# A change to a kernel

A Trainium2 kernel in raw Bass. Each change is traced through the code before it is run; then its result is given, and at the end why.

## The inputs

The reference program's inputs, by name, type and shape:

~~~text
x: float32 [8, 512, 256]
ctx_1024: float32 [8, 512, 256]
mask_Bx16xSxS2_ff0: float32 [8, 16, 512, 512]
L0_attn_Wq_amp: float32 [256, 256]
L0_attn_Wk_amp: float32 [256, 256]
L0_attn_Wq_phi: float32 [256, 256]
L0_attn_Wk_phi: float32 [256, 256]
L0_attn_Wv: float32 [256, 256]
L0_attn_Wo: float32 [256, 256]
L0_attn_score_log_scale: float32 [16]
L0_xattn_W_q: float32 [256, 512]
L0_xattn_W_k: float32 [256, 512]
L0_xattn_W_v: float32 [256, 256]
L0_xattn_W_o: float32 [256, 256]
L0_xattn_lambda_q1: float32 [16, 16]
L0_xattn_lambda_k1: float32 [16, 16]
L0_xattn_lambda_q2: float32 [16, 16]
L0_xattn_lambda_k2: float32 [16, 16]
L0_xattn_rms_scale: float32 [16]
L0_ffn_w_router: float32 [256]
L0_ffn_w_block: float32 [256, 256]
~~~

## The kernel

This version passes the check below. Parts that the changes do not touch are left out, as marked.

~~~python
import numpy as np
from contextlib import ExitStack
import concourse.bass as bass
from concourse import mybir
P = 128
B, S, D, H = 8, 512, 256, 16
DH = D // H
TB = S // P
DC = D // P
F = 2 * DH
TERMS = P // F
VW = DH + 1
HALF = H // 2
BANK = 512
# ... lines 15 to 22 left out
QUADS1, QUADS2 = H // 4, H // 2
GROUPS1, GROUPS2 = 5, 8
G1, G2 = QUADS1 * GROUPS1, QUADS2 * GROUPS2
G = G1 + G2
SLOTS = 7
assert G % SLOTS == 0
SETS = QUADS1 + 2 * QUADS2
def self_place(r, kb):
    p, odd = divmod(r, 2)
    bank, off = [[(0, 0), (1, 0), (2, 0), (1, 384)], [(3, 0), (4, 0), (2, 256), (4, 384)]][odd][kb]
    return 5 * p + bank, off, S - kb * P
# ... lines 34 to 60 stand in the diff
    + [(("attT2", c), ("attT2_sb", c), "X") for c in range(DC)]
    + [(("o1T", 2), ("att1", 2), "S")]
    + [(("wo2", p), ("y2", p), "X") for p in range(2)]
    + [(("o1T", 3), ("att1", 3), "S"), (("k2", 0, 0), ("k2_split", 0), "S")]
# ... lines 65 to 80 stand in the diff
    xT_in=1, x_in=1, ctx_in=1, mask_in0=H, mask_in1=H, out_st=1,
    misc_full=0, scores=G, exps=G, causal=QUADS1 * 10, pv=SETS, oT_sb=QUADS1 + QUADS2, mask_seen=2 * H,
    abs_x=TB, exp_x=TB, ln_x=TB, softplus=TB, v1_sb=TB, sq1=TB, ss1=TB, rs_ln=1, rs=1, rs_scaled=1, amp_n=TB,
    tanh=TB, sin=TB, abs_t=TB, cos=TB, w_cos=TB, w_sin=TB, hi1=4 * TB, lo1=4 * TB, dup1=6 * TB,
    q1_stacked=2 * TB, k1_stacked=2 * TB, den1=QUADS1, rden1=QUADS1, att1=QUADS1,
    attT1_sb=DC, y1=2, stats1=TB, aggr1=TB, ln1_var=1, ln1_rstd=1, x1=TB, x1T_sb=DC,
    k2_hi=2 * TB, k2_split=2 * TB, k2_dup=4 * TB, v2_sb=TB, q2_hi=2 * TB, q2_split=2 * TB, q2_dup=2 * TB,
    q2_stacked=2 * TB, k2_stacked=4 * TB, o2_sb=QUADS2, rden2=1, rden2_lam=1, o2_norm=1, o2_diff=1, o2_sq=1, o2_ms=1,
    rms_ln=1, rms_r=1, att2=1, attT2_sb=DC, y2=2, stats2=TB, aggr2=TB, ln2_var=1, ln2_rstd=1, x2=TB, x2T_sb=DC,
    route=TB, srow_sb=2, gt=2 * TB - 1, eq=TB, cnt_sum=1, rank=1, sel=1, keep=1, half_sel=1,
    h_sb=2, h_sq=1, h_w=1, h_u=1, h_tanh=1, h_g=1, h_gs=TB, y3=TB, stats3=TB, aggr3=TB, ln3_var=1, ln3_rstd=1, out=TB,
# ... lines 92 to 113 left out
    k2_split=TB, q2_split=TB, q2_stacked=TB, k2_stacked=2 * TB, o2_sb=0, rden2=0, rden2_lam=0, o2_norm=0, o2_diff=0,
# ... lines 115 to 124 left out
        number, self.bank, self.claims = {}, {}, {}
        last = {} if wraps is None else {n % 2: (*u[1], u[2], wraps) for n, u in enumerate(uses[-2:])}
        for n, (use, event, side) in enumerate(uses):
# ... lines 128 to 139 left out
        self.it, self.reg, self.off = it, reg, off
    def at(self, n, const=0):
        return self.off * n + const if self.reg is None else self.reg * n + (self.off * n + const)
# ... lines 143 to 146 left out
        self.b0 = Batch(self, reg, B - 1 if order is LAST else 0)
        self.b1 = self.b0 if exact else Batch(self, reg, 0 if order is FIRST else 1)
        self.per = PER_EXACT if exact else PER
def build(nc, t):
    f32, f16, i32 = mybir.dt.float32, mybir.dt.float16, mybir.dt.int32
    ALU, ACT, AX = mybir.AluOpType, mybir.ActivationFunctionType, mybir.AxisListType
    with ExitStack() as ctx:
# ... lines 154 to 157 left out
        sem = {e: ctx.enter_context(nc.semaphore(e)) for e in (*PER, *ROUND, "s_k", "s_q", "c_k", "c_q", "above", "flag_sum", "flag_pe", "flag")}
# ... lines 159 to 164 left out
        w_v2, w_o2, w_ffn = sb("w_v2", [DC, D]), sb("w_o2", [DC, D]), sb("w_ffn", [DC, D])
# ... lines 166 to 173 left out
        xT, x_tok, ctxT = sb("xT", [DC, S]), sb("x_tok", [TB, D]), sb("ctxT", [DC, S])
# ... lines 175 to 182 left out
        vals1, vals2 = sb("vals1", [TB, H, VW]), sb("vals2", [TB, H, VW])
        ex = sb("ex", [SLOTS, 2 * BANK])
# ... lines 185 to 187 left out
        den1, rden1 = sb("den1", [QUADS1, TB, 4]), sb("rden1", [TB, 4])
        att1, att2, att_T = sb("att1", [TB, D]), sb("att2", [TB, D]), sb("att_T", [DC, S])
        x1, x2 = sb("x1", [TB, D]), sb("x2", [TB, D])
        xT2 = sb("xT2", [DC, S])
# ... lines 192 to 196 left out
        ok_t = small[:, S:S + 2 * TB * H]
# ... lines 198 to 204 left out
        flat = lambda a: a.rearrange("p a b -> p (a b)")
        psS = [ps("psS0", 2 * BANK), ps("psS1", 2 * BANK)]
        psO = [ps("psO0", BANK), ps("psO1", BANK)]
        psM = [ps("psM0", BANK), ps("psM1", BANK)]
        def nth(b, event, k=0):
# ... lines 210 to 218 left out
        def bank(b, use):
            return psM[b.it.order.bank[use]]
        def bank16(b, use):
            return bank(b, use)[:, :].bitcast(f16)
        def filled(b, use):
            o = b.it.order
            n = o.base + o.number[use] + 1
            return sem["misc_full"], n if b.it.reg is None else b.it.reg * o.len + n
# ... lines 227 to 231 left out
        def nth_in_round(i, event, k=0):
# ... lines 233 to 244 left out
        nothing = lambda *a: None
# ... lines 246 to 251 left out
        JK = NC4 * S
# ... lines 253 to 265 left out
        def _(sp_):
# ... lines 267 to 292 left out
            def load_ctx(b):
                n = b.at(1)
                sp_.wait_ge(*nth(b, "k2_split", -1))
                sp_.wait_ge(*nth(b, "v2_sb", -1))
                sp_.dma_start(ctxT[:], t["ctxT"][n].rearrange("(c p) s -> p c s", p=P)).then_inc(sem["ctx_in"], 16)
# ... lines 298 to 301 left out
            def load_mask(b, batch, n):
                rows = t["mask"][batch, n // 2].rearrange("(p a) k -> p (a k)", p=P)
# ... lines 304 to 320 stand in the diff
                def mask_round(i, c, qb, r):
                    sp_.wait_ge(*nth_in_round(i, "c_z", -1))
# ... lines 323 to 429 left out
        def _(act):
# ... lines 431 to 453 left out
                                         ).then_inc(sem["exps"], 1)
# ... lines 455 to 467 left out
                nc.scalar.activation(tt[:, a, :], bank(b, ("amp", a))[:, :], ACT.Abs).then_inc(sem["abs_x"], 1)
# ... lines 469 to 472 left out
            def phases(b):
# ... lines 474 to 477 left out
                    nc.scalar.activation(tt[:, a, :], bank(b, ("phi", a))[:, :], ACT.Tanh).then_inc(sem["tanh"], 1)
# ... lines 479 to 488 left out
            def amplitude_rs(b):
                rsqrt(b, flat(rs[:]), flat(ss[:]), 1.0 / DH, SELF_EPS, ("ss1", TB - 1), "rs_ln", "rs")
            def rms(b):
                rsqrt(b, flat(ms2), flat(ms2), 1.0 / DH, RMS_EPS, ("o2_ms", 0), "rms_ln", "rms_r")
            def gelu(b):
                act.wait_ge(*nth(b, "h_sb", 1))
                nc.scalar.activation(g_t, h_t, ACT.Square).then_inc(sem["h_sq"], 1)
                table("sin_tanh")
# ... lines 497 to 524 stand in the diff
                    log_part(b, a)
# ... lines 526 to 531 stand in the diff
            run(act, body)
            if_needed(act, again)
        @block.vector
        def _(dve):
# ... lines 536 to 556 left out
            def scan_mask(b, n):
                dve.wait_ge(*nth(b, f"mask_in{n % 2}", n // 2))
                if n == 0:
                    dve.wait_ge(*nth(b, "bad_max", -1))
                v.tensor_scalar(mask_t[:, n % 2, :], mask_t[:, n % 2, :], 0.0, 0.0, ALU.not_equal, ALU.max,
                                accum_out=mask_bad[:, n:n + 1]).then_inc(sem["mask_seen"], 1)
            def layer_norm_stats(b, a, src, ready, n):
                dve.wait_ge(*nth(b, *ready))
                v.bn_stats(st6[:, n - 1, a, :], src).then_inc(sem[f"stats{n}"], 1)
                dve.wait_ge(*nth(b, f"stats{n}", a))
                hold(dve)
                v.bn_aggr(mv[:, n - 1, a, :], st6[:, n - 1, a, :]).then_inc(sem[f"aggr{n}"], 1)
            def normalise(b, a, dst, src, n, event):
                dve.wait_ge(*nth(b, f"ln{n}_rstd"))
                v.tensor_scalar(dst, src, mv[:, n - 1, a, 0:1], rstd[:, n - 1, a:a + 1], ALU.subtract, ALU.mult
                                ).then_inc(sem[event], 1)
            def heads(half):
                return slice(half * HALF, (half + 1) * HALF)
            def stack(b, use, event, k, dst, scale=None):
                dve.wait_ge(*filled(b, use))
                src = bank16(b, use).rearrange("p (h c) -> p h c", h=HALF)
                if scale is None:
                    v.tensor_copy(dst, src).then_inc(sem[event], 1)
                else:
                    v.tensor_scalar(dst, src, scale, None, ALU.mult).then_inc(sem[event], 1)
            def softplus(b, a):
                dve.wait_ge(*filled(b, ("amp", a)))
                dve.wait_ge(*nth(b, "ln_x", a))
                if a == 0:
# ... lines 586 to 596 stand in the diff
                                ).then_inc(sem["ss1"], 1)
            def scale_rs(b):
                dve.wait_ge(*nth(b, "rs"))
                v.tensor_tensor(rs[:, :, 0:H], rs[:, :, 0:H], head_scale[:].unsqueeze(1).broadcast_to((P, TB, H)),
                                ALU.mult).then_inc(sem["rs_scaled"], 1)
            def split_self(b, half, a):
# ... lines 603 to 605 left out
                def parts(qk):
                    c = qk * D + half * (HALF * DH)
                    src = work[:, 1:3, a, c:c + HALF * DH].rearrange("p w (h d) -> p w h d", d=DH)
                    dst = s[:, qk * HALF:(qk + 1) * HALF].rearrange("p h t (w d) -> p t w h d", w=2)
# ... lines 610 to 618 left out
                v.tensor_copy(s[:, 0:HALF, 1:3, :], s[:, 0:HALF, 0:4:3, :]).then_inc(sem["dup1"], 1)
                dve.wait_ge(*nth(b, "lo1", 2 * n + 1))
                v.tensor_copy(s[:, HALF:, 1, :], s[:, HALF:, 3, :]).then_inc(sem["dup1"], 1)
                v.tensor_copy(s[:, HALF:, 2, :], s[:, HALF:, 0, :]).then_inc(sem["dup1"], 1)
            def stack_self(b, half, a):
                cs = slice(a * P, (a + 1) * P)
                stack(b, ("qT1", half, a), "q1_stacked", half * TB + a, q_st[:, heads(half), cs])
                stack(b, ("kT1", half, a), "k1_stacked", half * TB + a, k_st[:, 0, heads(half), cs])
# ... lines 627 to 632 left out
                v.tensor_tensor(s[:, HALF:, 3, :], src, s[:, HALF:, 0, :], ALU.subtract).then_inc(sem["k2_split"], 1)
# ... lines 634 to 636 left out
            def stack_k2(b, half, a):
                for j in range(2):
                    stack(b, ("kT2", half, a), "k2_stacked", 2 * (half * TB + a) + j,
                          k_st[:, j, heads(half), a * P:(a + 1) * P], half_mask[:, j:j + 1])
# ... lines 641 to 646 left out
                v.tensor_tensor(s[:, 0:HALF, 3, :], src, s[:, 0:HALF, 0, :], ALU.subtract).then_inc(sem["q2_split"], 1)
                dve.wait_ge(*nth(b, "q2_split", n))
                v.tensor_copy(s[:, 0:HALF, 1:3, :], s[:, 0:HALF, 0:4:3, :]).then_inc(sem["q2_dup"], 1)
            def stack_q2(b, half, a):
                stack(b, ("qT2", half, a), "q2_stacked", half * TB + a, q_st[:, heads(half), a * P:(a + 1) * P])
            def evacuate_oT(b, quad):
                dve.wait_ge(*nth(b, "pv", quad if quad < QUADS1 else QUADS1 + 2 * (quad - QUADS1) + 1))
                v.tensor_copy(oT[:, quad % 2, :], psO[quad % 2][:, :]).then_inc(sem["oT_sb"], 1)
# ... lines 655 to 659 left out
                v.tensor_copy(den1[:, q], o[:, :, :, DH]).then_inc(sem["den1"], 1)
# ... lines 661 to 665 left out
                                ).then_inc(sem["att1"], 1)
            def cross_output(b, q):
                dve.wait_ge(*filled(b, ("o2T", q)))
                v.tensor_copy(o2[:, :, 4 * q:4 * q + 4, :],
                              bank(b, ("o2T", q)).rearrange("p (a r c) -> p a r c", a=TB, r=4)[:, :, :, 0:DH + 1]
                              ).then_inc(sem["o2_sb"], 1)
# ... lines 672 to 709 left out
            def to_sbuf(b, name, event, dst):
                for c in range(DC):
                    dve.wait_ge(*filled(b, (name, c)))
                    v.tensor_copy(dst[:, c, :], bank(b, (name, c))[:, :]).then_inc(sem[event], 1)
            def add_residual(b, name, event, dst, residual):
                for p in range(2):
                    dve.wait_ge(*filled(b, (name, p)))
                    v.tensor_tensor(flat(dst[:, 2 * p:2 * p + 2, :]), bank(b, (name, p))[:, :],
                                    flat(residual[:, 2 * p:2 * p + 2, :]), ALU.add).then_inc(sem[event], 1)
            def route_scores(b):
                for a in range(TB):
                    dve.wait_ge(*nth(b, "x2", a))
                    if a:
# ... lines 723 to 729 stand in the diff
                    v.tensor_copy(srow[:, p * 2 * P:(p + 1) * 2 * P], bank(b, ("srow", p))[:, 0:2 * P]
                                  ).then_inc(sem["srow_sb"], 1)
            def hidden(b):
                for p in range(2):
                    dve.wait_ge(*filled(b, ("ffn", p)))
                    v.tensor_copy(h_t[:, p, :], bank(b, ("ffn", p))[:, :]).then_inc(sem["h_sb"], 1)
            def gelu_argument(b):
                dve.wait_ge(*nth(b, "h_sq"))
                v.tensor_scalar(g_t, g_t, GELU_A, 1.0, ALU.mult, ALU.add).then_inc(sem["h_w"], 1)
                dve.wait_ge(*nth(b, "h_w"))
                v.tensor_tensor(u_t, g_t, h_t, ALU.mult).then_inc(sem["h_u"], 1)
            def rank_tokens(b):
                dve.wait_ge(*nth(b, "srow_sb", 1))
# ... lines 743 to 765 left out
            def output(b):
# ... lines 767 to 777 left out
                for a in range(TB):
                    layer_norm_stats(b, a, y[:, a, :], ("y3", a), 3)
                for a in range(TB):
# ... lines 781 to 813 stand in the diff
                if x:
                    evacuate_oT(b0, QUADS1 + QUADS2 - 1)
                    cross_output(b0, QUADS2 - 1)
# ... lines 817 to 832 left out
                if x:
                    mean_squares(b0)
                    rms_norm(b0)
                    to_sbuf(b0, "attT2", "attT2_sb", att_T)
                if s:
                    evacuate_oT(b1, 2)
# ... lines 839 to 890 stand in the diff
            dve.wait_ge(sem["bad_acc"], B)
            v.tensor_scalar(ok_sum[:], ok_sum[:], float(B * TB * 3 * H), None, ALU.not_equal).then_inc(sem["flag_sum"], 1)
# ... lines 893 to 896 left out
            v.tensor_scalar(flag_f[0:1, :], psO[0][0:1, 0:1], FLAGS_FROM, None, ALU.is_gt).then_inc(sem["flag_sum"], 1)
            dve.wait_ge(sem["flag_sum"], 4)
            v.tensor_copy(flag_i[0:1, :], flag_f[0:1, :]).then_inc(sem["flag"], 1)
            def stack32(b, use, event, k0, parts):
                dve.wait_ge(*filled(b, use))
                a = use[2]
                src = bank(b, use).rearrange("p (c s) -> p c s", c=NC4)
                for j, part in enumerate(parts):
                    dst = part[:, 0:JK].rearrange("p (c s) -> p c s", c=NC4)[:, :, a * P:(a + 1) * P]
# ... lines 906 to 960 left out
            def again(it):
                b = it.b1
                for a in range(TB):
                    softplus(b, a)
                for a in range(TB):
                    sum_squares(b, a)
                scale_rs(b)
                for a in range(TB):
                    dve.wait_ge(*nth(b, "w_sin", a))
                    for w, event, cols in ((tt, "wk_cos", slice(0, DH)), (sn, "wk_sin", slice(DH, F))):
                        v.tensor_copy(wk[:, :, cols], w[:, a, :].rearrange("p (g d) -> p g d", d=DH)
                                      ).then_inc(sem[event], 1)
                    stack32(b, ("qT1", 0, a), "q1_stacked", a, [q32])
# ... lines 974 to 995 stand in the diff
                rounds(dve, b, cross_chunk, cross_block, cross_round)
# ... lines 997 to 1000 left out
                for a in range(TB):
                    layer_norm_stats(b, a, y[:, a, :], ("y2", a // 2), 2)
# ... lines 1003 to 1009 stand in the diff
                rank_tokens(b)
# ... lines 1011 to 1013 left out
        def _(pe):
            mm = nc.tensor.matmul
            def claim(b, use, waited=None):
# ... lines 1017 to 1020 left out
                event, k, side, crossing = last
# ... lines 1022 to 1033 left out
            def project_block(b, use, srcT, a, w, width, w0=0):
                claim(b, use)
                project(b, use, srcT[:, :, a * P:(a + 1) * P], w, width, w0=w0)
# ... lines 1037 to 1041 left out
            def token_to_feature(b, name, src):
                for c in range(DC):
                    claim(b, (name, c))
                    transpose_blocks(b, (name, c), [src[:, a, c * P:(c + 1) * P] for a in range(TB)], ident[:])
            def out_project(b, name, srcT, w, waited):
                pe.wait_ge(*nth(b, waited, DC - 1))
                for p in range(2):
                    claim(b, (name, p), waited)
# ... lines 1050 to 1072 stand in the diff
            def k2_job(b, half, a):
                pe.wait_ge(*nth(b, "k2_dup", 2 * (half * TB + a) + 1))
                staged(b, "kT2", half, a, 1)
            def project_k2(b, half, a):
                if half == 0 and a == 0:
                    pe.wait_ge(*nth(b, "ctx_in"))
                project_block(b, ("k2", half, a), ctxT, a, w_k2, D, w0=half * D)
            def project_q2(b, half, a):
                project_block(b, ("q2", half, a), xT2, a, w_q2, D, w0=half * D)
            def scores_ready(b, g):
                pe.wait_ge(*nth(b, "exps", g - 2))
            def untranspose(b, use, quad):
                pe.wait_ge(*nth(b, "oT_sb", quad))
                claim(b, use)
                transpose_blocks(b, use, [oT[:, quad % 2, a * P:(a + 1) * P] for a in range(TB)], ident[:])
            def self_scores(b, q, groups):
                blocks = [[] for _ in range(2 * GROUPS1)]
# ... lines 1090 to 1093 left out
                for g in groups:
# ... lines 1095 to 1100 left out
                    for half in range(2):
                        for r, kb, off, w in blocks[2 * g + half]:
                            h = 4 * q + r
                            i = mm(psS[n % 2][:, half * BANK + off:half * BANK + off + w],
                                   k_st[:, 0, h, kb * P:(kb + 1) * P], q_st[:, h, kb * P:S], start=True, stop=True,
                                   skip_group_check=True)
                    i.then_inc(sem["scores"], 1)
            def self_values(b, q):
# ... lines 1109 to 1112 left out
                for kb in range(TB):
                    for r in range(4):
# ... lines 1115 to 1117 left out
                        i = mm(psO[q % 2][32 * r:32 * r + VW, kb * P:S], vals1[:, kb, 4 * q + r, :],
                               ex[:, (q * GROUPS1 + g) % SLOTS, c:c + w], start=(kb == 0), stop=(kb == TB - 1),
                               skip_group_check=True)
                i.then_inc(sem["pv"], 1)
            def cross_group(b, n):
                q, rest = divmod(n - G1, GROUPS2)
                pair, stream = divmod(rest, 4)
                h, j = 2 * q + stream // 2, stream % 2
                if rest == 0 and q % (QUADS2 // 2) == 0:
                    half = q // (QUADS2 // 2)
                    pe.wait_ge(*nth(b, "q2_stacked", half * TB + TB - 1))
                    pe.wait_ge(*nth(b, "k2_stacked", 2 * (half * TB + TB) - 1))
                scores_ready(b, n)
                for half in range(2):
                    kb = 2 * pair + half
# ... lines 1133 to 1153 stand in the diff
                    if p == 0:
                        pe.wait_ge(*nth(b, "route", TB - 1))
                    transpose_blocks(b, ("srow", p), [route[:, a:a + 1].broadcast_to((P, P))
                                                      for a in range(2 * p, 2 * p + 2)], ident[:])
            pe.wait_ge(const_in, 16 * N_CONST)
            pe.wait_ge(pool_const, POOL_CONST)
# ... lines 1160 to 1188 stand in the diff
                    untranspose(b0, ("o2T", QUADS2 - 1), QUADS1 + QUADS2 - 1)
                if s:
# ... lines 1191 to 1214 left out
                if s:
# ... lines 1216 to 1218 left out
                    pe.wait_ge(*nth(b1, "att1", QUADS1 - 1))
                    token_to_feature(b1, "attT1", att1)
                    k2_job(b1, 0, 0)
# ... lines 1222 to 1246 stand in the diff
            def transpose32(b, a, n):
                for name, h0 in (("qT" + n, 0), ("kT" + n, H)):
# ... lines 1249 to 1269 left out
            def cross_round(i, c, qb, r):
# ... lines 1271 to 1274 left out
                ins.then_inc(sem["c_scores"], 1)
                exact_values(i, c, r, "c", vals2)
# ... lines 1277 to 1284 stand in the diff
                    transpose32(b, a, "1")
                pe.wait_ge(*nth(b, "k1_stacked", TB - 1))
                pe.wait_ge(*nth(b, "v1_sb", TB - 1))
                rounds(pe, b, nothing, lambda bq, c, qb: pe.wait_ge(sem["s_q"], bq + 1), self_round)
                pe.wait_ge(sem["s_out"], b.reg * (H * TB) + H * TB)
# ... lines 1290 to 1294 left out
                for a in range(TB):
# ... lines 1296 to 1298 left out
                    pe.wait_ge(*nth(b, "q2_split", a))
                    transpose32(b, a, "2")
                pe.wait_ge(*nth(b, "k2_stacked", 2 * TB - 1))
                rounds(pe, b, nothing, lambda bq, c, qb: pe.wait_ge(sem["c_q"], bq + 1), cross_round)
                pe.wait_ge(*nth(b, "att2"))
                token_to_feature(b, "attT2", att2)
                out_project(b, "wo2", att_T, w_o2, "attT2_sb")
# ... lines 1306 to 1312 stand in the diff
           L0_xattn_lambda_q1, L0_xattn_lambda_k1, L0_xattn_lambda_q2, L0_xattn_lambda_k2, L0_xattn_rms_scale,
           L0_ffn_w_router, L0_ffn_w_block):
# ... lines 1315 to 1340 left out
~~~

## The check

Each version is built for the chip and then run in the instruction-level simulator with its race detector on. The run must end, and the outputs must be finite and agree with the reference within bounds. A version can fail by a data race, a semaphore race, a deadlock, NaN or inf, wrong values, a read of memory that it has not written, or a refusal by the build. The simulator fills memory that was never written with NaN and refuses most reads of bytes that still belong to an earlier tile.

## Change 1, to the kernel above

~~~diff
--- before.py
+++ after.py
@@ -34,27 +34,45 @@
 def set_of(g):
     return g // GROUPS1 if g < G1 else QUADS1 + (g - G1) // 4
 STEPS = 2 * QUADS2
-def step_uses(m):
+CUT = TB
+AMP_STEP = CUT + 1
+PHI_STEP = AMP_STEP + TB + 1
+JOB_STEP = STEPS - TB
+def late_uses(m):
     uses = []
-    if m and m % 2 == 0:
-        uses += [(("o2T", m // 2 - 1), ("o2_sb", m // 2 - 1), "X")]
-    if 1 <= m <= TB:
-        a = m - 1
-        uses += [(("qT2", 1, a), ("q2_stacked", TB + a), "X"), (("kT2", 1, a), ("k2_stacked", 2 * (TB + a) + 1), "X")]
-    if m < TB:
-        uses += [(("k2", 1, m), ("k2_split", TB + m), "X"), (("q2", 1, m), ("q2_split", TB + m), "X")]
-    if TB <= m < 2 * TB:
-        uses += [(("amp", m - TB), ("softplus", m - TB), "S"), (("v1", m - TB), ("v1_sb", m - TB), "S")]
+    if m % 2:
+        uses += [(("o2T", (m - 3) // 2), ("o2_sb", (m - 3) // 2), "X")]
+    if AMP_STEP <= m < AMP_STEP + TB:
+        a = m - AMP_STEP
+        uses += [(("amp", a), ("softplus", a), "S"), (("v1", a), ("v1_sb", a), "S")]
     if m == PHI_STEP:
-        uses += [(("phi", a), ("tanh", a), "S") for a in range(TB)]
-    if m >= STEPS - TB:
-        uses += job_uses(0, m - STEPS + TB)
+        uses += [(("phi", a), ("tanh", a), "S") for a in range(2)]
+    if m == PHI_STEP + 1:
+        uses += [(("phi", a), ("tanh", a), "S") for a in range(2, TB)]
+    if m >= JOB_STEP:
+        uses += job_uses(0, m - JOB_STEP)
     return uses
 def job_uses(half, a):
     return [(("qT1", half, a), ("q1_stacked", half * TB + a), "S"), (("kT1", half, a), ("k1_stacked", half * TB + a), "S")]
-PHI_STEP = 9
+def early_uses(m):
+    uses = []
+    if m == 3:
+        uses += [(("o2T", 0), ("o2_sb", 0), "S")]
+    if m:
+        uses += [(("qT2", 1, m - 1), ("q2_stacked", TB + m - 1), "S")]
+    uses += [(("k2", 1, m), ("k2_split", TB + m), "S")]
+    if m:
+        uses += [(("kT2", 1, m - 1), ("k2_stacked", 2 * (TB + m - 1) + 1), "S")]
+    uses += [(("q2", 1, m), ("q2_split", TB + m), "S")]
+    if m == 0:
+        uses += [(("x2T", c), ("x2T_sb", c), "X") for c in range(DC)]
+    if m == 1:
+        uses += [(("srow", p), ("srow_sb", p), "X") for p in range(2)]
+    if m == 2:
+        uses += [(("ffn", p), ("h_sb", p), "X") for p in range(2)]
+    return uses
 LOOP_USES = (
-    [u for m in range(STEPS) for u in step_uses(m)]
+    [u for m in range(CUT, STEPS) for u in late_uses(m)]
     + [(("o2T", QUADS2 - 1), ("o2_sb", QUADS2 - 1), "X")] + job_uses(1, 0)
     + [(("o1T", 0), ("att1", 0), "S")] + [u for a in range(1, TB) for u in job_uses(1, a)]
     + [(("o1T", 1), ("att1", 1), "S")]
@@ -65,16 +83,17 @@
     + [(("attT1", c), ("attT1_sb", c), "S") for c in range(DC)]
     + [(("kT2", 0, 0), ("k2_stacked", 1), "S"), (("k2", 0, 1), ("k2_split", 1), "S")]
     + [(("wo1", p), ("y1", p), "S") for p in range(2)]
-    + [(("kT2", 0, 1), ("k2_stacked", 3), "S")]
-    + [(("x2T", c), ("x2T_sb", c), "X") for c in range(DC)]
-    + [(("srow", p), ("srow_sb", p), "X") for p in range(2)]
-    + [(("ffn", p), ("h_sb", p), "X") for p in range(2)]
-    + [u for a in (2, 3) for u in ((("k2", 0, a), ("k2_split", a), "S"), (("kT2", 0, a), ("k2_stacked", 2 * a + 1), "S"))]
+    + [(("kT2", 0, 1), ("k2_stacked", 3), "S"), (("k2", 0, 2), ("k2_split", 2), "S")]
+    + [(("v2", a), ("v2_sb", a), "S") for a in range(TB)]
+    + [(("kT2", 0, 2), ("k2_stacked", 5), "S"), (("k2", 0, 3), ("k2_split", 3), "S")]
     + [(("x1T", c), ("x1T_sb", c), "S") for c in range(DC)]
-    + [(("v2", a), ("v2_sb", a), "S") for a in range(TB)]
+    + [(("kT2", 0, 3), ("k2_stacked", 7), "S")]
     + [(("q2", 0, 0), ("q2_split", 0), "S")]
-    + [u for a in range(1, TB) for u in ((("q2", 0, a), ("q2_split", a), "S"), (("qT2", 0, a - 1), ("q2_stacked", a - 1), "S"))]
+    + [u for a in range(1, TB) for u in (
+        (("q2", 0, a), ("q2_split", a), "S"), (("qT2", 0, a - 1), ("q2_stacked", a - 1), "S"))]
     + [(("qT2", 0, TB - 1), ("q2_stacked", TB - 1), "S")]
+    + [u for m in range(CUT) for u in early_uses(m)]
+    + [(("qT2", 1, TB - 1), ("q2_stacked", 2 * TB - 1), "S"), (("kT2", 1, TB - 1), ("k2_stacked", 4 * TB - 1), "S")]
 )
 assert len(LOOP_USES) % 2 == 0 and {u[2] for u in LOOP_USES[-2:]} == {"S"}
 PER = dict(
@@ -304,17 +323,14 @@
                 sp_.wait_ge(*nth(b, "mask_seen", n - 2))
                 sp_.dma_start(mask_t[:, n % 2, :], rows[:, (n % 2) * 2 * S:(n % 2 + 1) * 2 * S]
                               ).then_inc(sem[f"mask_in{n % 2}"], 16)
-            CTX_TILE = 10
             def body(it):
                 if it.s:
                     load_x(it.b1)
-                    if not it.x:
-                        load_ctx(it.b1)
-                batch = it.b0.at(1)
-                for n in range(2 * H if it.x else 0):
-                    if n == CTX_TILE and it.s:
-                        load_ctx(it.b1)
-                    load_mask(it.b0, batch, n)
+                    load_ctx(it.b1)
+                for n in range(2 * CUT, 2 * H if it.x else 0):
+                    load_mask(it.b0, it.b0.at(1), n)
+                for n in range(2 * CUT if it.s else 0):
+                    load_mask(it.b1, it.b1.at(1), n)
                 if it.x:
                     store(it.b0)
             def again(it):
@@ -497,28 +513,41 @@
                 act.wait_ge(*nth(b, "h_u", 0))
                 nc.scalar.activation(u_t, u_t, ACT.Tanh, scale=GELU_C).then_inc(sem["h_tanh"], 1)
                 table("exp_ln")
+            def to_sbuf(b, name, event, dst):
+                for c in range(DC):
+                    act.wait_ge(*filled(b, (name, c)))
+                    nc.scalar.activation(dst[:, c, :], bank(b, (name, c))[:, :], ACT.Copy).then_inc(sem[event], 1)
+            def cross_values(b):
+                for a in range(TB):
+                    act.wait_ge(*filled(b, ("v2", a)))
+                    nc.scalar.activation(vals2[:, a, :, 0:DH], bank(b, ("v2", a))[:, 0:D].rearrange(
+                        "p (h d) -> p h d", d=DH), ACT.Copy).then_inc(sem["v2_sb"], 1)
             def body(it):
+                x, s, b0, b1 = it.x, it.s, it.b0, it.b1
                 cross_scale = DH ** -0.5
-                for m in range(STEPS):
+                for m in range(CUT, STEPS):
                     g = G1 + 4 * m
-                    if it.x:
-                        exps(it.b0, range(g, g + 2), cross_scale)
-                    if it.s and TB < m <= 2 * TB:
-                        log_part(it.b1, m - TB - 1)
-                    if it.x:
-                        exps(it.b0, range(g + 2, g + 4), cross_scale)
-                    if it.s and m == PHI_STEP:
-                        phases(it.b1)
-                    if it.s and m == PHI_STEP + 1:
-                        amplitude_rs(it.b1)
-                if it.s:
-                    exps(it.b1, range(3 * GROUPS1), 1.0)
-                if it.x:
-                    rms(it.b0)
-                if it.s:
-                    exps(it.b1, range(3 * GROUPS1, G1), 1.0)
-                if it.x:
-                    gelu(it.b0)
+                    if x:
+                        exps(b0, range(g, g + 2), cross_scale)
+                    if s and AMP_STEP < m <= AMP_STEP + TB:
+                        log_part(b1, m - AMP_STEP - 1)
+                    if x:
+                        exps(b0, range(g + 2, g + 4), cross_scale)
+                    if s and m == PHI_STEP:
+                        amplitude_rs(b1)
+                        phases(b1)
+                if s:
+                    exps(b1, range(3 * GROUPS1), 1.0)
+                if x:
+                    rms(b0)
+                if s:
+                    exps(b1, range(3 * GROUPS1, G1), 1.0)
+                    to_sbuf(b1, "attT1", "attT1_sb", att_T)
+                    cross_values(b1)
+                    to_sbuf(b1, "x1T", "x1T_sb", xT2)
+                    exps(b1, range(G1, G1 + 4 * CUT), cross_scale)
+                if x:
+                    gelu(b0)
             def again(it):
                 b = it.b1
                 for a in range(TB):
@@ -526,6 +555,9 @@
                 phases(b)
                 amplitude_rs(b)
                 rounds(act, b, nothing, nothing, self_exp)
+                to_sbuf(b, "attT1", "attT1_sb", att_T)
+                to_sbuf(b, "x1T", "x1T_sb", xT2)
+                cross_values(b)
                 rounds(act, b, nothing, nothing, cross_exp)
                 rms(b)
                 gelu(b)
@@ -586,11 +618,9 @@
                     dve.wait_ge(*nth(b, "y3", -1 if b.it.exact else -1 - TB))
                 v.scalar_tensor_tensor(sp[:, a, :], bank(b, ("amp", a))[:, :], 0.0, tt[:, a, :], ALU.max, ALU.add
                                        ).then_inc(sem["softplus"], 1)
-                values(b, a, "v1", vals1)
-            def values(b, a, name, vals):
-                dve.wait_ge(*filled(b, (name, a)))
-                v.tensor_copy(vals[:, a, :, 0:DH], bank(b, (name, a))[:, 0:D].rearrange("p (h d) -> p h d", d=DH)
-                              ).then_inc(sem[name + "_sb"], 1)
+                dve.wait_ge(*filled(b, ("v1", a)))
+                v.tensor_copy(vals1[:, a, :, 0:DH], bank(b, ("v1", a))[:, 0:D].rearrange("p (h d) -> p h d", d=DH)
+                              ).then_inc(sem["v1_sb"], 1)
             def sum_squares(b, a):
                 dve.wait_ge(*nth(b, "sq1", a))
                 v.tensor_reduce(ss[:, a, :], sn[:, a, :].rearrange("p (g d) -> p g d", d=DH), AX.X, ALU.add
@@ -723,7 +753,7 @@
                         dve.wait_ge(*nth(b, "route", a - 1))
                     v.scalar_tensor_tensor(junk[:, 0:D], x2[:, a, :], 1.0, w_route[:], ALU.mult, ALU.mult,
                                            accum_out=route[:, a:a + 1]).then_inc(sem["route"], 1)
-            srow = att_T[:, 0, :]
+            srow = flat(att1[:])[:, 0:S]
             def row_of_scores(b):
                 for p in range(2):
                     dve.wait_ge(*filled(b, ("srow", p)))
@@ -781,33 +811,26 @@
                     normalise(b, a, y[:, a, :], y[:, a, :], 3, "out")
             def body(it):
                 x, s, b0, b1 = it.x, it.s, it.b0, it.b1
-                for m in range(STEPS):
-                    if x and m and m % 2 == 0:
-                        evacuate_oT(b0, QUADS1 + m // 2 - 1)
+                for m in range(CUT, STEPS):
+                    if x and m % 2:
+                        cross_output(b0, (m - 3) // 2)
+                    if s and AMP_STEP < m <= AMP_STEP + TB:
+                        softplus(b1, m - AMP_STEP - 1)
+                    if s and AMP_STEP + 2 <= m < AMP_STEP + 2 + TB:
+                        sum_squares(b1, m - AMP_STEP - 2)
+                    if s and m == PHI_STEP + 1:
+                        scale_rs(b1)
+                    if s and m == JOB_STEP:
+                        split_self(b1, 0, 0)
+                        split_self(b1, 0, 1)
+                    if s and m > JOB_STEP:
+                        a = m - JOB_STEP - 1
+                        stack_self(b1, 0, a)
+                        split_self(b1, (a + 2) // TB, (a + 2) % TB)
                     if x:
                         scan_mask(b0, 2 * m)
-                    if s and TB < m <= 2 * TB:
-                        softplus(b1, m - TB - 1)
-                    if s and TB + 2 <= m < 2 * TB + 2:
-                        sum_squares(b1, m - TB - 2)
-                    if s and m == PHI_STEP + 2:
-                        scale_rs(b1)
-                    if s and m == STEPS - TB:
-                        split_self(b1, 0, 0)
-                        split_self(b1, 0, 1)
-                    if s and m > STEPS - TB:
-                        a = m - (STEPS - TB) - 1
-                        stack_self(b1, 0, a)
-                        split_self(b1, (a + 2) // TB, (a + 2) % TB)
-                    if x and m and m % 2 == 0:
-                        cross_output(b0, m // 2 - 1)
-                    if x and 1 <= m <= TB:
-                        stack_q2(b0, 1, m - 1)
-                        stack_k2(b0, 1, m - 1)
-                    if x and m < TB:
-                        split_k2(b0, 1, m)
-                        split_q2(b0, 1, m)
-                    if x:
+                        if m % 2 == 0:
+                            evacuate_oT(b0, QUADS1 + m // 2 - 1)
                         scan_mask(b0, 2 * m + 1)
                 if s:
                     stack_self(b1, 0, TB - 1)
@@ -839,52 +862,67 @@
                     self_output(b1, 2)
                 if x:
                     add_residual(b0, "wo2", "y2", y, x1)
-                    for a in range(TB):
-                        layer_norm_stats(b0, a, y[:, a, :], ("y2", a // 2), 2)
                 if s:
                     evacuate_oT(b1, 3)
                     self_output(b1, 3)
                     split_k2(b1, 0, 0)
-                    to_sbuf(b1, "attT1", "attT1_sb", att_T)
-                    check_den(b1, 0, den1[:].rearrange("p q a r -> p (q a r)"), ok_t[:, 0:H * TB])
                 if x:
                     for a in range(TB):
-                        normalise(b0, a, x2[:, a, :], y[:, a, :], 2, "x2")
-                if s:
+                        layer_norm_stats(b0, a, y[:, a, :], ("y2", a // 2), 2)
+                if s:
+                    check_den(b1, 0, den1[:].rearrange("p q a r -> p (q a r)"), ok_t[:, 0:H * TB])
                     stack_k2(b1, 0, 0)
                     split_k2(b1, 0, 1)
-                if x:
-                    route_scores(b0)
-                if s:
                     dve.wait_ge(*nth(b1, "x_in"))
                     add_residual(b1, "wo1", "y1", x_tok, x_tok)
                     for a in range(TB):
                         layer_norm_stats(b1, a, x_tok[:, a, :], ("y1", a // 2), 1)
                     stack_k2(b1, 0, 1)
-                if x:
-                    to_sbuf(b0, "x2T", "x2T_sb", xT2)
-                    row_of_scores(b0)
-                    hidden(b0)
-                if s:
                     for a in range(TB):
                         normalise(b1, a, x1[:, a, :], x_tok[:, a, :], 1, "x1")
                     split_k2(b1, 0, 2)
                     stack_k2(b1, 0, 2)
                     split_k2(b1, 0, 3)
                 if x:
-                    gelu_argument(b0)
+                    for a in range(TB):
+                        normalise(b0, a, x2[:, a, :], y[:, a, :], 2, "x2")
                 if s:
                     stack_k2(b1, 0, 3)
-                    to_sbuf(b1, "x1T", "x1T_sb", xT2)
-                    for a in range(TB):
-                        values(b1, a, "v2", vals2)
                     split_q2(b1, 0, 0)
                     for a in range(1, TB):
                         split_q2(b1, 0, a)
                         stack_q2(b1, 0, a - 1)
                     stack_q2(b1, 0, TB - 1)
                 if x:
-                    rank_tokens(b0)
+                    route_scores(b0)
+                for m in range(CUT):
+                    if s:
+                        if m == 3:
+                            cross_output(b1, 0)
+                        if m:
+                            stack_q2(b1, 1, m - 1)
+                        split_k2(b1, 1, m)
+                        if m:
+                            stack_k2(b1, 1, m - 1)
+                        split_q2(b1, 1, m)
+                    if x and m == 0:
+                        to_sbuf(b0, "x2T", "x2T_sb", att_T)
+                    if x and m == 1:
+                        row_of_scores(b0)
+                    if x and m == 2:
+                        hidden(b0)
+                    if s:
+                        scan_mask(b1, 2 * m)
+                        if m == 2:
+                            evacuate_oT(b1, QUADS1)
+                        scan_mask(b1, 2 * m + 1)
+                    if x and m == 1:
+                        rank_tokens(b0)
+                if s:
+                    stack_q2(b1, 1, TB - 1)
+                    stack_k2(b1, 1, TB - 1)
+                if x:
+                    gelu_argument(b0)
                     output(b0)
             run(dve, body)
             dve.wait_ge(sem["ok_acc"], HEAD + B * PER["ok_acc"])
@@ -974,22 +1012,18 @@
                     stack32(b, ("kT1", 0, a), "k1_stacked", a, [k32[:, 0:JK]])
                 dve.wait_ge(*nth(b, "k1_stacked", TB - 1))
                 rounds(dve, b, self_chunk, self_block, self_round)
-                to_sbuf(b, "attT1", "attT1_sb", att_T)
                 dve.wait_ge(*nth(b, "x_in"))
                 add_residual(b, "wo1", "y1", x_tok, x_tok)
                 for a in range(TB):
                     layer_norm_stats(b, a, x_tok[:, a, :], ("y1", a // 2), 1)
                 for a in range(TB):
                     normalise(b, a, x1[:, a, :], x_tok[:, a, :], 1, "x1")
-                to_sbuf(b, "x1T", "x1T_sb", xT2)
                 for a in range(TB):
                     for use, part, event in ((("k2", 0, a), slice(H, 2 * H), "k2_split"),
                                              (("q2", 0, a), slice(0, H), "q2_split")):
                         dve.wait_ge(*filled(b, use))
                         v.tensor_copy(wk[:, part, :], bank(b, use).rearrange("p (h f) -> p h f", f=F)
                                       ).then_inc(sem[event], 1)
-                        if part.start:
-                            values(b, a, "v2", vals2)
                     stack32(b, ("qT2", 0, a), "q2_stacked", a, [q32])
                     stack32(b, ("kT2", 0, a), "k2_stacked", 2 * a, [k32[:, j * JK:(j + 1) * JK] for j in range(2)])
                 dve.wait_ge(*nth(b, "k2_stacked", 2 * TB - 1))
@@ -1003,7 +1037,7 @@
                 for a in range(TB):
                     normalise(b, a, x2[:, a, :], y[:, a, :], 2, "x2")
                 route_scores(b)
-                to_sbuf(b, "x2T", "x2T_sb", xT2)
+                to_sbuf(b, "x2T", "x2T_sb", att_T)
                 row_of_scores(b)
                 hidden(b)
                 gelu_argument(b)
@@ -1050,23 +1084,27 @@
                     for e in range(2):
                         a = 2 * p + e
                         project(b, (name, p), srcT[:, :, a * P:(a + 1) * P], w, D, e * D, last=(e == 1))
-            def amplitudes_and_values(b, a):
+            def amplitudes(b, a):
                 if a == 0:
                     pe.wait_ge(*nth(b, "xT_in"))
                 project_block(b, ("amp", a), xT, a, w_amp, 2 * D)
+            def self_attention_values(b, a):
                 project_block(b, ("v1", a), xT, a, w_v1, D)
-            def phases(b):
-                for a in range(TB):
+            def phases(b, blocks):
+                for a in blocks:
                     project_block(b, ("phi", a), xT, a, w_phi, 2 * D)
             def staged(b, name, half, a, kind):
                 claim(b, (name, half, a))
                 transpose_blocks(b, (name, half, a),
                                  [stag[:, a % 2, kind * HALF + h].rearrange("p t f -> p (t f)") for h in range(HALF)],
                                  ident16[:], f16)
-            def self_job(b, half, a):
-                pe.wait_ge(*nth(b, "dup1", 3 * (half * TB + a) + 2))
-                staged(b, "qT1", half, a, 0)
-                staged(b, "kT1", half, a, 1)
+            def self_job(b, half, a, kinds=(0, 1)):
+                if 0 in kinds:
+                    pe.wait_ge(*nth(b, "dup1", 3 * (half * TB + a)))
+                    staged(b, "qT1", half, a, 0)
+                if 1 in kinds:
+                    pe.wait_ge(*nth(b, "dup1", 3 * (half * TB + a) + 2))
+                    staged(b, "kT1", half, a, 1)
             def q2_job(b, half, a):
                 pe.wait_ge(*nth(b, "q2_dup", half * TB + a))
                 staged(b, "qT2", half, a, 0)
@@ -1133,21 +1171,36 @@
                     i = mm(psS[n % 2][:, half * BANK:(half + 1) * BANK], k_st[:, j, h, kb * P:(kb + 1) * P],
                            q_st[:, h, :], start=True, stop=True)
                 i.then_inc(sem["scores"], 1)
-            def cross_values(b, m):
+            def cross_values(b, m, half):
                 q, pair = divmod(m, 2)
                 g0 = G1 + 4 * m
-                pe.wait_ge(*nth(b, "exps", g0 + 3))
-                if pair == 0:
-                    pe.wait_ge(*nth(b, "oT_sb", QUADS1 + q - 2))
-                if m == 0:
-                    pe.wait_ge(*nth(b, "v2_sb", TB - 1))
-                for half in range(2):
-                    kb = 2 * pair + half
-                    for stream in range(4):
-                        i = mm(psO[q % 2][32 * stream:32 * stream + VW, :], vals2[:, kb, 2 * q + stream // 2, :],
-                               ex[:, (g0 + stream) % SLOTS, half * BANK:(half + 1) * BANK],
-                               start=(kb == 0), stop=(kb == TB - 1), skip_group_check=True)
-                i.then_inc(sem["pv"], 1)
+                if half == 0:
+                    pe.wait_ge(*nth(b, "exps", g0 + 3))
+                    if pair == 0:
+                        pe.wait_ge(*nth(b, "oT_sb", QUADS1 + q - 2))
+                    if m == 0:
+                        pe.wait_ge(*nth(b, "v2_sb", TB - 1))
+                kb = 2 * pair + half
+                for stream in range(4):
+                    i = mm(psO[q % 2][32 * stream:32 * stream + VW, :], vals2[:, kb, 2 * q + stream // 2, :],
+                           ex[:, (g0 + stream) % SLOTS, half * BANK:(half + 1) * BANK],
+                           start=(kb == 0), stop=(kb == TB - 1), skip_group_check=True)
+                if half == 1:
+                    i.then_inc(sem["pv"], 1)
+            def cross_step(b, m, between=nothing, after=nothing):
+                g = G1 + 4 * m
+                if b is not None:
+                    cross_group(b, g)
+                between()
+                if b is not None:
+                    cross_group(b, g + 1)
+                    if m:
+                        cross_values(b, m - 1, 0)
+                    cross_group(b, g + 2)
+                    if m:
+                        cross_values(b, m - 1, 1)
+                    cross_group(b, g + 3)
+                after()
             def score_row(b):
                 for p in range(2):
                     claim(b, ("srow", p))
@@ -1160,29 +1213,30 @@
             pe.wait_ge(dve_const, DVE_CONST)
             def body(it):
                 x, s, b0, b1 = it.x, it.s, it.b0, it.b1
-                for m in range(STEPS):
-                    for stream in range(4 if x else 0):
-                        cross_group(b0, G1 + 4 * m + stream)
-                        if stream == 1 and m:
-                            cross_values(b0, m - 1)
-                    if x and m and m % 2 == 0:
-                        untranspose(b0, ("o2T", m // 2 - 1), QUADS1 + m // 2 - 1)
-                    if x and 1 <= m <= TB:
-                        q2_job(b0, 1, m - 1)
-                        k2_job(b0, 1, m - 1)
-                    if x and m < TB:
-                        project_k2(b0, 1, m)
-                        project_q2(b0, 1, m)
-                    if s and TB <= m < 2 * TB:
-                        amplitudes_and_values(b1, m - TB)
-                    if s and m == PHI_STEP:
-                        phases(b1)
-                    if s and m >= STEPS - TB:
-                        self_job(b1, 0, m - STEPS + TB)
+                for m in range(CUT, STEPS):
+                    def between():
+                        if x and m % 2:
+                            q = (m - 3) // 2
+                            untranspose(b0, ("o2T", q), QUADS1 + q)
+                        if s and AMP_STEP <= m < AMP_STEP + TB:
+                            amplitudes(b1, m - AMP_STEP)
+                        if s and m == PHI_STEP + 1:
+                            phases(b1, range(2, TB))
+                        if s and m >= JOB_STEP:
+                            self_job(b1, 0, m - JOB_STEP, (0,))
+                    def after():
+                        if s and AMP_STEP <= m < AMP_STEP + TB:
+                            self_attention_values(b1, m - AMP_STEP)
+                        if s and m == PHI_STEP:
+                            phases(b1, range(2))
+                        if s and m >= JOB_STEP:
+                            self_job(b1, 0, m - JOB_STEP, (1,))
+                    cross_step(b0 if x else None, m, between, after)
                 if s:
                     self_scores(b1, 0, range(2))
                 if x:
-                    cross_values(b0, STEPS - 1)
+                    cross_values(b0, STEPS - 1, 0)
+                    cross_values(b0, STEPS - 1, 1)
                 if s:
                     self_scores(b1, 0, range(2, GROUPS1))
                 if x:
@@ -1222,25 +1276,44 @@
                     project_k2(b1, 0, 1)
                     out_project(b1, "wo1", att_T, w_o1, "attT1_sb")
                     k2_job(b1, 0, 1)
-                if x:
-                    pe.wait_ge(*nth(b0, "x2", TB - 1))
-                    token_to_feature(b0, "x2T", x2)
-                    score_row(b0)
-                    out_project(b0, "ffn", xT2, w_ffn, "x2T_sb")
-                if s:
-                    for a in range(2, TB):
-                        project_k2(b1, 0, a)
-                        k2_job(b1, 0, a)
+                    project_k2(b1, 0, 2)
+                    for a in range(TB):
+                        project_block(b1, ("v2", a), ctxT, a, w_v2, D)
+                    k2_job(b1, 0, 2)
+                    project_k2(b1, 0, 3)
                     pe.wait_ge(*nth(b1, "x1", TB - 1))
                     token_to_feature(b1, "x1T", x1)
-                    for a in range(TB):
-                        project_block(b1, ("v2", a), ctxT, a, w_v2, D)
+                    k2_job(b1, 0, 3)
                     pe.wait_ge(*nth(b1, "x1T_sb", DC - 1))
                     project_q2(b1, 0, 0)
                     for a in range(1, TB):
                         project_q2(b1, 0, a)
                         q2_job(b1, 0, a - 1)
                     q2_job(b1, 0, TB - 1)
+                for m in range(CUT):
+                    def between():
+                        if s:
+                            if m == 3:
+                                untranspose(b1, ("o2T", 0), QUADS1)
+                            if m:
+                                q2_job(b1, 1, m - 1)
+                            project_k2(b1, 1, m)
+                    def after():
+                        if s:
+                            if m:
+                                k2_job(b1, 1, m - 1)
+                            project_q2(b1, 1, m)
+                        if x and m == 0:
+                            pe.wait_ge(*nth(b0, "x2", TB - 1))
+                            token_to_feature(b0, "x2T", x2)
+                        if x and m == 1:
+                            score_row(b0)
+                        if x and m == 2:
+                            out_project(b0, "ffn", att_T, w_ffn, "x2T_sb")
+                    cross_step(b1 if s else None, m, between, after)
+                if s:
+                    q2_job(b1, 1, TB - 1)
+                    k2_job(b1, 1, TB - 1)
             run(pe, body)
             pe.wait_ge(sem["flag_sum"], 3)
             mm(psO[0][0:1, 0:1], bad[:], ones1[:], start=True, stop=True).then_inc(sem["flag_pe"], 1)
@@ -1277,8 +1350,9 @@
             def again(it):
                 b = it.b1
                 for a in range(TB):
-                    amplitudes_and_values(b, a)
-                phases(b)
+                    amplitudes(b, a)
+                    self_attention_values(b, a)
+                phases(b, range(TB))
                 for a in range(TB):
                     pe.wait_ge(*nth(b, "wk_cos", a))
                     pe.wait_ge(*nth(b, "wk_sin", a))
@@ -1306,7 +1380,7 @@
                 pe.wait_ge(*nth(b, "x2", TB - 1))
                 token_to_feature(b, "x2T", x2)
                 score_row(b)
-                out_project(b, "ffn", xT2, w_ffn, "x2T_sb")
+                out_project(b, "ffn", att_T, w_ffn, "x2T_sb")
             if_needed(pe, again)
 def kernel(x, ctx_1024, mask_Bx16xSxS2_ff0, L0_attn_Wq_amp, L0_attn_Wk_amp, L0_attn_Wq_phi, L0_attn_Wk_phi, L0_attn_Wv,
            L0_attn_Wo, L0_attn_score_log_scale, L0_xattn_W_q, L0_xattn_W_k, L0_xattn_W_v, L0_xattn_W_o,
~~~

### Trace

1. The hunks, in order.
- Use lists: `step_uses` is replaced by `late_uses` (steps 4 to 15) and `early_uses` (steps 0 to 3, next batch). New constants: `CUT` = 4, `AMP_STEP` = 5, `PHI_STEP` = 10, `JOB_STEP` = 12. This fixes the numbering over the two banks psM0/psM1 and `misc_full`.
- Tail of `LOOP_USES`: v2 moves up, x2T, srow and ffn move into the early steps.
- SP: ctx is loaded at once; mask tiles 8..31 for b0, then 0..7 for b1, through `mask_t[:, n % 2]`.
- ACT: new `to_sbuf` and `cross_values` (att_T, xT2, vals2); the body runs m = 4..15, then the early exps and gelu. `again` gets the same copies.
- DVE: `values` goes inline for v1; srow moves from att_T to att1; the body is reordered; x2T goes to att_T; `again` follows.
- PE: amplitudes and v1 are split, phases take blocks, `self_job` takes kinds, `cross_values` takes halves, `cross_step` has `between` and `after`; ffn reads att_T; `again` follows.

2. PE claim order against the use list, late part. m=5: `between` claims o2T 1 and amp 0, `after` claims v1 0. m=6: amp 1, v1 1. m=7: o2T 2, amp 2, v1 2. m=10: phi 0, 1 in `after`. m=11: o2T 4, phi 2, 3. m=13: o2T 5, qT1, kT1. m=15: o2T 6, qT1, kT1. `late_uses` gives the same order, with `(m - 3) // 2` = 1..6 for odd m; o2T 7 follows and o2T 0 is in the early part. The orders agree.

3. Early part. m=0: k2, q2, x2T. m=1: qT2 0, k2, kT2 0, q2, srow. m=2: qT2 1, k2, kT2 1, q2, ffn. m=3: o2T 0, qT2 2, k2, kT2 2, q2. Then qT2 3, kT2 3. PE's `between` and `after`, then `q2_job` and `k2_job` behind the loop, claim exactly these. The middle part (kT2 0 1, k2 0 2, four v2, kT2 0 2, k2 0 3, x1T, kT2 0 3) agrees as well.

4. att_T now holds attT2 (b0), attT1 (b1), then x2T (b0). Can ACT's attT1 write pass PE's wo2 reads? `act.wait_ge(*filled(b, (name, c)))` waits for a transpose that PE issues after wo2, and the Trainium skill's TensorE page says matmuls complete in program order. The x2T write waits for `filled` of x2T, which comes after wo1. Closed. srow in att1: `filled(b, ("srow", p))` comes after the attT1 transposes that read att1. Closed on the PE side.

5. vals2: ACT's write waits for `filled` of v2, issued after the last `cross_values(b0, STEPS - 1, 1)`. Closed. Mask: `load_mask(b1, ..., 0)` waits for `mask_seen` -2, the last b0 tile of that parity. `scan_mask(b1, 0)` waits for `bad_max` of the previous batch; the lines that raise it are left out, so nothing is concluded there.

6. ex slots over the new halves of `cross_values`, at early m=3 with SLOTS = 7. Groups 32..35 reuse the slots of 25..28. Group 28 belongs to step 2, whose second half goes out before `cross_group(b, g + 3)`; that needs `exps` g+1 = 33, whose slot held 26, from step 1. No cycle here.

7. Now PE's `between` against ACT and DVE in a full iteration (x and s), late steps. m=5 first, g = 20 + 20 = 40. PE: `cross_group(b, g)`; `between()` claims o2T 1 and amp 0; groups 41, 42, 43 with `cross_values(4)`; `after()` claims v1 0. v1 0 is the second use after o2T 1, and DVE frees o2T 1 at m=5 by `cross_output(b0, (m - 3) // 2)` with no ACT help. ACT at m=5 runs exps 40..43 with no `log_part`, since the condition is `AMP_STEP < m`. Step 5 completes.

8. m=6, g = 44. PE issues `cross_group(b, 44)`, then `between()` runs `amplitudes(b1, 1)`, which does `claim(b, ("amp", 1))` before `cross_group(b, 45)`. What does that claim wait for? Uses from the list's start: o2T 1 = 0, amp 0 = 1, v1 0 = 2, amp 1 = 3. The visible `last = {n % 2: ...}` keys the pending use by parity, so amp 1 takes the bank of amp 0, whose event is `("softplus", 0)`. The claim body is partly left out, but a bank still to be read cannot be overwritten, and the tuple carries that event for the purpose.

9. Would another bank assignment avoid the dependency? There are only two, `psM = [ps("psM0", BANK), ps("psM1", BANK)]`. If amp 1 took the bank of v1 0, the event would be `v1_sb` 0, which DVE raises inside the same `softplus(b, a)` after the softplus instruction. If amp 0 and v1 0 shared a bank, v1 0 would wait for softplus 0 even earlier. So PE needs `softplus(b1, 0)` to run before it may issue group 45.

10. Where does DVE run it? `if s and AMP_STEP < m <= AMP_STEP + TB: softplus(b1, m - AMP_STEP - 1)` gives a = 0 at m=6. It begins with `dve.wait_ge(*filled(b, ("amp", a)))`, met, and `dve.wait_ge(*nth(b, "ln_x", a))`, which needs ACT's ln for block 0.

11. Where does ACT produce that? The whole new body is printed, and its only call is `log_part(b1, m - AMP_STEP - 1)`, a = 0 at m=6, placed after `exps(b0, range(g, g + 2), cross_scale)`, that is groups 44 and 45. exps 45 reads the psS scores of group 45, so it needs `scores` for 45. PE raises that in `cross_group(b, g + 1)`, which stands after `between()`. ACT's queue is strict FIFO, so `log_part(0)` cannot pass exps 45.

12. Is there a lead that breaks the ring? PE cannot have issued group 45 earlier, because `cross_step` issues it only after `between()`. DVE cannot count an older `ln_x`: `nth(b, "ln_x", a)` addresses this batch, and ln_x for b1 is first raised here. The ring: PE claim amp 1 → DVE softplus 0 → ACT ln_x 0 → ACT exps 45 → PE scores 45 → PE claim amp 1.

13. Against the old order: PE issued all four groups of step m and only then `amplitudes_and_values(b1, m - TB)`, so at m=5 ACT had both scores it needed before `log_part(0)`. Moving the amp claim between groups g and g+1, while `log_part` stays behind exps g+1, creates the ring. The opening iteration (s only) has no b0 groups: ACT goes straight to `log_part` and it does not hang. The first full iteration does.

14. The later places, briefly. Steps 7 and 8 have the same ring (amp 2 is use 6; amp 3 is use 8, behind amp 2). At m=11, phi 2 is claimed in `between` and frees through o2T or tanh events; ACT raised tanh for phi 0, 1 at m=10 in `phases(b1)`, but that call covers all four blocks, with phi 2, 3 given by PE only at m=11 `between`, before ACT needs groups of step 11. No ring there.

15. Weighing: the copies, att_T sharing, slots and use numbering close on printed lines. The step 6 ring does not depend on timing and is met in the first iteration with both x and s, so waits that never end are forecast. The remaining doubt lies in the left-out bodies of claim, `exps` and `log_part`, and in a possible earlier report from unseen `bad_max` or GpSimd lines.

Verdict before the run: it deadlocks (chance of passing: 8 in 100).

### Result

The version deadlocked.

~~~text
DeadlockException: Deadlock detected!
simulate(): machine quiescent with 14 timeline(s) still parked — deadlock:
  Core 0: DVE waits for ACT, ACT waits for PE, PE waits for DVE.
  The program has branches, so an instruction said to be still to come may never run.
  Core 0: DVE is stuck at I-2869 (RegisterAlu, just before kernel.py:619): ln_x (Sem115) is 4 and must be >= 5. ACT I-1407 (Activation, kernel.py:488) would add 1, but comes 7 instructions after I-1389, where ACT is stuck; 7 more instructions would add to it.
  Core 0: ACT is stuck at I-1389 (EventSemaphore, just before kernel.py:469): scores (Sem107) is 145 and must be >= 146. PE I-5606 (Matmult, kernel.py:1171) adds 1 on each pass of its loop, and PE is stuck in that loop at I-5702; 131 more instructions would add to it.
  Core 0: PE is stuck at I-5702 (Matmult, kernel.py:1065): softplus (Sem116) is 4 and must be >= 5. DVE I-2871 (TensorScalarPtr, kernel.py:619) would add 1, but comes 1 instruction after I-2869, where DVE is stuck; 7 more instructions would add to it.
  Core 0: SP is stuck at I-8144 (FusedRegOps, just before kernel.py:324): mask_seen (Sem112) is 112 and must be >= 113. DVE I-2839 (TensorScalarPtr, kernel.py:593) adds 1 on each pass of its loop, and DVE is stuck in that loop at I-2869; 55 more instructions would
~~~

## Trying a fix

Steps 8 to 12 hold: softplus 4 of 5, ln_x 4 of 5, scores 145 of 146. ACT must run `log_part` before exps g+1. PE's o2T 2, 3, 5, 6 claims need softplus 1, 3 and q1_stacked 0, 2, which DVE raises behind `cross_output`; that call must follow them.

~~~diff
--- before.py
+++ after.py
@@ -529,9 +529,9 @@
                     g = G1 + 4 * m
                     if x:
-                        exps(b0, range(g, g + 2), cross_scale)
+                        exps(b0, range(g, g + 1), cross_scale)
                     if s and AMP_STEP < m <= AMP_STEP + TB:
                         log_part(b1, m - AMP_STEP - 1)
                     if x:
-                        exps(b0, range(g + 2, g + 4), cross_scale)
+                        exps(b0, range(g + 1, g + 4), cross_scale)
                     if s and m == PHI_STEP:
                         amplitude_rs(b1)
@@ -813,6 +813,4 @@
                 x, s, b0, b1 = it.x, it.s, it.b0, it.b1
                 for m in range(CUT, STEPS):
-                    if x and m % 2:
-                        cross_output(b0, (m - 3) // 2)
                     if s and AMP_STEP < m <= AMP_STEP + TB:
                         softplus(b1, m - AMP_STEP - 1)
@@ -828,4 +826,6 @@
                         stack_self(b1, 0, a)
                         split_self(b1, (a + 2) // TB, (a + 2) % TB)
+                    if x and m % 2:
+                        cross_output(b0, (m - 3) // 2)
                     if x:
                         scan_mask(b0, 2 * m)
~~~

Group g is issued before `between()`, so ACT reaches `log_part` and DVE frees amp 1. With `cross_output` after the softplus and stack calls, o2T 2, 3, 5 and 6 find their banks freed two uses earlier; v1 2, phi 3 and the later kT1 claims still find o2_sb raised. No use or count moves. The remaining risk is in left-out lines, above all when `bad_max` comes relative to `scan_mask(b1, 0)`, and in shared tiles during the first full iteration. Chance of passing: 72 in 100.

The patched version passed the check.

The run confirms that the patched orders pass together, though not on a chip. It cures the ring; no run tested the `cross_output` move alone. "ACT must run `log_part` before exps g+1" is too strong: by the printed order, claiming both o2T and amp in `after()` at steps 5 to 9, still ahead of v1, would also break the rings with ACT, and the use list would keep its order (not run). Moving amp alone would not: o2T 2 at step 7 and o2T 3 at step 9 would still wait in `between()` for softplus 1 and 3. Given up: exps g+1 and `cross_output` no longer go ahead of the self-attention work. The bank parity and the `bad_max` risk rest on left-out lines.

## Why change 1 failed

The deciding rule comes from the code and the message: each engine's queue is in order, and a wait is never met when the instruction that would raise it stands, through other engines, behind the waiter. A second cycle, which no run reached, needs only PE and DVE: a claim may not wait for a release that DVE holds behind its read of that same claim's use.

Before change 1, `amplitudes_and_values` followed all four groups, and `softplus` and `stack_self` stood ahead of `cross_output`.

A chip would hang too, since the Trainium skill on debugging hangs names unsatisfiable semaphore waits as a cause.

The trace in hindsight. The forecast was right. Steps 8 to 12 decided it, and the message confirms the three waits of the ring. Step 14 is incomplete for step 7 in "Steps 7 and 8 have the same ring": the ring holds there, but amp 2 is not its first claim. `untranspose` of o2T 2 (use 5) claims first, on amp 1's bank (use 3), and closes a cycle of PE and DVE alone (not run). The trace also missed the like cycles at steps 9, 13 and 15, at o2T 3, 5 and 6 (not run). The claims of o2T 2 and o2T 3 stand in a ring with ACT as well, since softplus 1 and 3 need `ln_x`, which ACT raises behind exps g+1 of the same step (not run). By the printed order the patched version has none of these. Step 8 rested partly on the left-out claim body; the result settles that for amp 1.

To carry over. When a claim on a two-bank rotation moves between two score groups, follow its release through every engine and check that none of them first needs the score group now behind the claim, or the result of the claimed use itself; do this at each step where another use joins the rotation.
